# A change to a kernel

A Trainium2 kernel in Tile for eight cores. Each change is traced through the code before it is run; then its result is given, and at the end why.

## The inputs

From the reference program:

~~~python
kernel_name = 'mk_seq_postln_d1_jaxref_r8_c134c4'
~~~

The reference program's inputs, by name, type and shape, before any split over the cores:

~~~text
L0_attn_x: bfloat16 [4, 512, 256]
L0_attn_w_q: bfloat16 [256, 2048]
L0_attn_b_q: bfloat16 [2048]
L0_attn_w_down: bfloat16 [256, 64]
L0_attn_b_down: bfloat16 [64]
L0_attn_w_up: bfloat16 [64, 1024]
L0_attn_b_up: bfloat16 [1024]
L0_attn_w_o: bfloat16 [2048, 256]
L0_attn_b_o: bfloat16 [256]
L0_attn_qn_w: bfloat16 [128]
L0_attn_kn_w: bfloat16 [128]
L0_attn_gate_w: bfloat16 [16, 128, 128]
L0_attn_gate_b: bfloat16 [16, 128]
L0_ffn_w1: bfloat16 [1024, 256]
L0_ffn_b1: bfloat16 [1024]
L0_ffn_w2: bfloat16 [256, 1024]
L0_ffn_b2: bfloat16 [256]
~~~

## The kernel

This version passes the check below.

~~~python
import math
import numpy as np
import ml_dtypes
from concourse import bass, mybir
F32 = mybir.dt.float32
BF16 = mybir.dt.bfloat16
I32 = mybir.dt.int32
ACT = mybir.ActivationFunctionType
ALU = mybir.AluOpType
AX = mybir.AxisListType
H, KV, D, T, NQ, C = 16, 4, 128, 512, 256, 256
KCOL = [0, 256, 448, 576, 640]
QOFF = [0, 64, 128, 192]
def input_shard_spec():
    return {"L0_attn_x": (("core_a", "core_b"), None, None)}
def _bf(a):
    return np.ascontiguousarray(a).astype(ml_dtypes.bfloat16)
def _tables():
    pos = np.arange(T, dtype=np.float64)
    inv = 1.0 / 10000.0 ** (np.arange(0, D, 2, dtype=np.float64) / D)
    j = np.arange(D) // 2
    ang = inv[(2 * j) % 64][:, None] * pos[None, :]
    cos = np.cos(ang)
    sgn = np.where(np.arange(D) % 2 == 0, 1.0, -1.0)[:, None]
    sin = np.sin(ang) * sgn
    ktab = np.concatenate([cos, sin], 1)
    start = 2.0 ** (-2.0 ** (-(math.log2(H) - 3)))
    slopes = [start * start ** i for i in range(H)]
    i = np.arange(NQ)
    kk = np.arange(128)
    dist = 2 * i[None, :] - kk[:, None]
    alibi = np.stack([np.where(dist >= -1, np.exp(-s * np.maximum(dist, -1)), 0.0) for s in slopes], 1)
    par_tabs = []
    for par in range(2):
        q = 2 * i + par
        k = np.arange(T)
        caus = np.where(k[None, :] <= q[:, None], 0.0, -1e30)
        eye = (k[None, :] == q[:, None]).astype(np.float64)
        par_tabs.append(np.concatenate(
            [caus[:128, :256], caus[128:], eye[:128, :256], eye[128:],
             cos[:, par::2], sin[:, par::2]], 1))
    ptab = np.stack(par_tabs)
    swap = np.zeros((128, 128))
    swap[np.arange(128), np.arange(128) ^ 1] = 1.0
    msel = np.zeros((128, 128))
    mdup = np.zeros((128, 128))
    for p in range(128):
        msel[p if p < 64 else (p - 64) ^ 1, p] = 1.0
        mdup[p % 64, p] = 1.0
        mdup[64 + p % 64, p] = 1.0
    misc = np.concatenate([np.eye(128), swap, msel, mdup], 1)
    sw64 = np.arange(64) ^ 1
    ksel = np.concatenate([cos[:64], sin[sw64]], 0)
    qsel = np.stack([np.concatenate([cos[:64, par::2], sin[sw64][:, par::2]], 0) for par in range(2)])
    oneh = np.zeros((16, 16, 128))
    for a in range(16):
        oneh[a, a, :] = 1.0
    return ktab, alibi, ptab, misc, oneh, ksel, qsel
def kernel(tc, ins, outs):
    nc = tc.nc
    x = ins["L0_attn_x"]
    g = {k.replace("L0_attn_", "").replace("L0_ffn_", "f_"): v for k, v in ins.items()}
    out = outs[0]
    ktab_n, alibi_n, ptab_n, misc_n, oneh_n, ksel_n, qsel_n = _tables()
    ktab_d = nc.inline_tensor(_bf(ktab_n), name="c_ktab")
    alibi_d = nc.inline_tensor(_bf(alibi_n), name="c_alibi")
    ptab_d = nc.inline_tensor(_bf(ptab_n), name="c_ptab")
    misc_d = nc.inline_tensor(_bf(misc_n), name="c_misc")
    oneh_d = nc.inline_tensor(_bf(oneh_n), name="c_oneh")
    ksel_d = nc.inline_tensor(np.ascontiguousarray(ksel_n, dtype=np.float32), name="c_ksel")
    qsel_d = nc.inline_tensor(np.ascontiguousarray(qsel_n, dtype=np.float32), name="c_qsel")
    pid = nc.partition_id()
    par = pid % 2
    import contextlib
    es = contextlib.ExitStack()
    with es:
        cst = es.enter_context(tc.sbuf_pool(name="cst", bufs=1))
        wk = es.enter_context(tc.sbuf_pool(name="wk", bufs=2))
        pbig = es.enter_context(tc.psum_pool(name="pbig", bufs=2))
        psm = es.enter_context(tc.psum_pool(name="psm", bufs=3))
        def big(name):
            return pbig.tile([128, 4, 256], F32, name=name, tag="big")
        def sm(name, shape, dt=F32):
            return psm.tile(shape, dt, name=name, tag="sm")
        ones = cst.tile([128, 512], BF16, name="ones")
        nc.vector.memset(ones[:].bitcast(F32), float(np.array([0x3F803F80], np.uint32).view(np.float32)[0]))
        keep = psm.tile([128, 512], F32, name="sums", tag="keep", bufs=1)
        def warm(n, dst=None):
            for _ in range(n):
                nc.tensor.matmul(keep[:, 64:512] if dst is None else dst, ones[:, 0:128], ones[:, 0:448], start=True, stop=True)
        ET = mybir.EngineType
        with tc.manual_schedule(engines={ET.PE, ET.Activation, ET.Pool}):
            wqsel = cst.tile([128, 3, 128], BF16, name="wqsel")
            nc.vector.memset(wqsel[:, 2, :], 0.0)
            xt = cst.tile([128, 4, C], BF16, name="xt")
            nc.sync.dma_start(out=xt[:], in_=x[0].rearrange("(n p) c -> p n c", p=128))
            misc = cst.tile([128, 4, 128], BF16, name="misc")
            nc.scalar.dma_start(out=misc[:], in_=misc_d[:, :].rearrange("p (a b) -> p a b", a=4))
            xq = cst.tile([128, 2, C], BF16, name="xq")
            nc.gpsimd.dma_start(out=xq[:], in_=x[0].rearrange("(t p two) c -> two p t c", two=2, p=128)[bass.ds(par, 1)].squeeze(0))
            wdn = cst.tile([128, 2, 64], BF16, name="wdn")
            nc.sync.dma_start(out=wdn[:], in_=g["w_down"][:, :].rearrange("(n p) c -> p n c", p=128))
            bdn = cst.tile([64, 1], BF16, name="bdn")
            nc.scalar.dma_start(out=bdn[:], in_=g["b_down"][:].unsqueeze(1))
            wup = cst.tile([65, 1024], BF16, name="wup")
            nc.sync.dma_start(out=wup[0:64, :], in_=g["w_up"][:, :])
            nc.scalar.dma_start(out=wup[64:65, :], in_=g["b_up"][:].unsqueeze(0))
            nw = cst.tile([128, 2], BF16, name="nw")
            nc.gpsimd.dma_start(out=nw[:, 1:2], in_=g["kn_w"][:].unsqueeze(1))
            nc.gpsimd.dma_start(out=nw[:, 0:1], in_=g["qn_w"][:].unsqueeze(1))
            wq_r = g["w_q"][:, :].rearrange("(n p) c -> p n c", p=128)
            nc.sync.dma_start(out=wqsel[:, 0:2, 0:64], in_=wq_r[:, :, 0:64])
            nc.scalar.dma_start(out=wqsel[0:1, 2, 0:64], in_=g["b_q"][0:64].unsqueeze(0))
            nc.scalar.preload_act_table(ACT.Sqrt)
            kself = cst.tile([128, T], F32, name="kself")
            nc.sync.dma_start(out=kself[:], in_=ksel_d[:, :])
            qself = cst.tile([128, NQ], F32, name="qself", tag="qself")
            nc.gpsimd.dma_start(out=qself[:], in_=qsel_d[bass.ds(par, 1), :, :].squeeze(0))
            ptab = cst.tile([128, 2048], BF16, name="ptab")
            nc.gpsimd.dma_start(out=ptab[:, 0:768], in_=ptab_d[bass.ds(par, 1), :, 0:768].squeeze(0))
            wq = cst.tile([128, 2, 2048], BF16, name="wq", tag="wq")
            bq = cst.tile([128, 2048], BF16, name="bq", tag="bq")
            nc.vector.memset(bq[:].bitcast(F32), 0.0)
            nc.sync.dma_start(out=wq[:, :, 0:512], in_=wq_r[:, :, 0:512])
            nc.sync.dma_start(out=bq[0:1, :], in_=g["b_q"][:].unsqueeze(0))
            ktab = cst.tile([128, 2, T], BF16, name="ktab")
            nc.sync.dma_start(out=ktab[:], in_=ktab_d[:, :].rearrange("p (a b) -> p a b", a=2))
            for c4 in range(1, 4):
                nc.sync.dma_start(out=wq[:, :, c4 * 512:(c4 + 1) * 512], in_=wq_r[:, :, c4 * 512:(c4 + 1) * 512])
            nc.gpsimd.dma_start(out=ptab[:, 768:2048], in_=ptab_d[bass.ds(par, 1), :, 768:2048].squeeze(0))
            oneh = cst.tile([16, 16, 128], BF16, name="oneh")
            nc.sync.dma_start(out=oneh[:], in_=oneh_d[:, :, :])
            w1 = cst.tile([128, 8, C], BF16, name="w1")
            w2 = cst.tile([128, 2, 1024], BF16, name="w2")
            alibi = cst.tile([128, H, 256], BF16, name="alibi", tag="alibi")
            gw = cst.tile([128, H, D], BF16, name="gw")
            wo = cst.tile([128, H, C], BF16, name="wo")
            gbr = cst.tile([16, 128], BF16, name="gbr")
            rows = cst.tile([128, 1536], BF16, name="rows")
            def late_loads():
                nc.vector.memset(w1[0:1, 0, 0:1], 0.0)
                nc.sync.dma_start(out=w1[:], in_=g["f_w1"][:, :].rearrange("(n p) c -> p n c", p=128))
                nc.sync.dma_start(out=w2[:], in_=g["f_w2"][:, :].rearrange("(n p) c -> p n c", p=128))
                nc.sync.dma_start(out=alibi[:], in_=alibi_d[:, :, :])
                nc.sync.dma_start(out=gw[:], in_=g["gate_w"][:, :, :].rearrange("h d e -> d h e"))
                nc.sync.dma_start(out=gbr[:], in_=g["gate_b"][:, :])
                nc.sync.dma_start(out=wo[:], in_=g["w_o"][:, :].rearrange("(h p) c -> p h c", p=128))
                nc.sync.dma_start(out=rows[0:1, 0:1024], in_=g["f_b1"][:].unsqueeze(0))
                nc.sync.dma_start(out=rows[0:1, 1024:1280], in_=g["f_b2"][:].unsqueeze(0))
                nc.sync.dma_start(out=rows[0:1, 1280:1536], in_=g["b_o"][:].unsqueeze(0))
            ident = misc[:, 0, :]
            swap = misc[:, 1, :]
            cb = cst.tile([128, 4], F32, name="cb")
            nc.vector.memset(cb[:, 0:1], -30.0)
            nc.vector.memset(cb[:, 1:2], 1e-6)
            nc.vector.memset(cb[:, 2:3], 1e-5)
            neg30, eps6, eps5, junk = cb[:, 0:1], cb[:, 1:2], cb[:, 2:3], cb[:, 3:4]
            onesf = cst.tile([128, 128], F32, name="onesf")
            nc.vector.memset(onesf[:], 1.0)
            lat = cst.tile([65, T], BF16, name="lat")
            nc.vector.memset(lat[64:65, :], 1.0)
            v1 = cst.tile([128, 4, KV, 129], BF16, name="v1")
            nc.gpsimd.memset(v1[:, :, :, 128:129], 1.0)
            def touch(func, dep):
                nc.scalar.activation(junk, dep, func, scale=0.0)
            def swapped(dst, src):
                d = dst.rearrange("p (j two) -> p j two", two=2)
                v = src.rearrange("p (j two) -> p j two", two=2)
                nc.gpsimd.tensor_copy(out=d[:, :, 0], in_=v[:, :, 1])
                nc.gpsimd.tensor_copy(out=d[:, :, 1], in_=v[:, :, 0])
            wsel = cst.tile([65, 128], BF16, name="wsel")
            nc.gpsimd.tensor_copy(out=wsel[:, 0:64], in_=wup[:, 0:64])
            swapped(wsel[:, 64:128], wup[:, 0:64])
            mdupf = cst.tile([128, 128], F32, name="mdupf")
            nc.gpsimd.tensor_copy(out=mdupf[:], in_=misc[:, 3, :])
            for c in range(3):
                swapped(wqsel[:, c, 64:128], wqsel[:, c, 0:64])
            nc.gpsimd.memset(rows[:].bitcast(F32), 0.0)
            warm(8)
            xT = cst.tile([128, 2, T], BF16, name="xT")
            xTp = sm("xTp", [128, 2, T], BF16)
            for c in range(2):
                for n in range(4):
                    nc.tensor.transpose(xTp[:, c, n * 128:(n + 1) * 128], xt[:, n, c * 128:(c + 1) * 128], ident)
                nc.vector.tensor_copy(out=xT[:, c, :], in_=xTp[:, c, :])
            warm(2)
            lat_lo = cst.tile([64, T], BF16, name="lat_lo")
            latp = sm("latp", [64, T])
            for c in range(2):
                nc.tensor.matmul(latp[:], wdn[:, c, :], xT[:, c, :], start=(c == 0), stop=(c == 1))
            nc.vector.tensor_scalar(lat[0:64, :], latp[:], bdn[:], None, ALU.add)
            nc.vector.scalar_tensor_tensor(lat_lo[:], latp[:], bdn[:], lat[0:64, :], ALU.add, ALU.subtract)
            xqT = cst.tile([128, 2, NQ], BF16, name="xqT")
            xqTp = sm("xqTp", [128, 2, NQ], BF16)
            for n in range(2):
                for c in range(2):
                    nc.tensor.transpose(xqTp[:, c, n * 128:(n + 1) * 128], xq[:, n, c * 128:(c + 1) * 128], ident)
            nc.vector.tensor_copy(out=xqT[:], in_=xqTp[:])
            idf = cst.tile([128, 128], F32, name="idf")
            nc.vector.tensor_copy(out=idf[:], in_=ident)
            krr = cst.tile([128, KV, 2, T], BF16, name="krr")
            kw = cst.tile([128, 2, T], BF16, name="kw", tag="kw")
            ssk = cst.tile([128, 16], F32, name="ssk")
            rks = cst.tile([128, 16], F32, name="rks")
            rk = cst.tile([128, 16], F32, name="rk")
            ssq = keep[:, 0:32].rearrange("p (a b) -> p a b", a=2)
            sskp = keep[:, 32:48]
            nwsp = keep[:, 48:50]
            ksb = cst.tile([128, KV, T], BF16, name="ksb", tag="ksb")
            ksq = {}
            def k_sq(kv):
                q = wk.tile([128, T], BF16, name="sqk", bufs=4)
                if kv == 0:
                    nc.scalar.activation(q[:], kp01v[:, 0:512], ACT.Square)
                else:
                    nc.gpsimd.tensor_tensor(q[:], ksb[:, kv, :], ksb[:, kv, :], ALU.mult)
                ksq[kv] = q
            def k_sumsq(kv):
                for K in range(4):
                    nc.tensor.matmul(sskp[:, kv * 4 + K:kv * 4 + K + 1], ksq[kv][:, K * 128:(K + 1) * 128], ones[:, 0:1], start=True, stop=True)
            def k_norm(kvs):
                sl = slice(kvs[0] * 4, kvs[-1] * 4 + 4)
                nc.scalar.activation(ssk[:, sl], sskp[:, sl], ACT.Sqrt, bias=eps6, scale=1.0 / D)
                nc.vector.reciprocal(rk[:, sl], ssk[:, sl])
                nc.vector.tensor_scalar(rks[:, sl], rk[:, sl], 1.0 / (30.0 * math.sqrt(D)), None, ALU.mult)
            kb = {}
            def k_tab(kv):
                b1 = wk.tile([128, T], BF16, name="kb1", bufs=4)
                b2 = wk.tile([128, T], BF16, name="kb2", bufs=4)
                nc.gpsimd.tensor_tensor(b1[:], ksb[:, kv, :], kw[:, 0, :], ALU.mult)
                nc.gpsimd.tensor_tensor(b2[:], ksb[:, kv, :], kw[:, 1, :], ALU.mult)
                kb[kv] = (b1, b2)
            def k_rope(kv):
                b1, b2 = kb[kv]
                for j, (u, w) in enumerate([(b1, b2), (b2, b1)]):
                    r1 = sm("r1", [128, T])
                    nc.tensor.matmul(r1[:], ident, u[:], start=True, stop=False)
                    nc.tensor.matmul(r1[:], swap, w[:], start=False, stop=True)
                    if kv < 4:
                        nc.scalar.copy(krr[:, kv, j, :], r1[:])
                    else:
                        nc.vector.tensor_copy(out=krr[:, kv, j, :], in_=r1[:])
            qsa = cst.tile([128, 16, NQ], BF16, name="qsa", tag="qsa")
            qss = [qsa[:, 4 * i:4 * i + 4, :] for i in range(4)]
            qps, sqs = {}, {}
            def q_mm(kv):
                qp = big("qp")
                for h in range(4):
                    hc = slice((kv * 4 + h) * 128, (kv * 4 + h + 1) * 128)
                    for c in range(2):
                        nc.tensor.matmul(qp[:, h, :], wq[:, c, hc], xqT[:, c, :], start=(c == 0), stop=False)
                    nc.tensor.matmul(qp[:, h, :], bq[:, hc], ones[:, 0:256], start=False, stop=True)
                qps[kv] = qp
            def q_out(kv):
                nc.scalar.copy(qss[kv], qps[kv][:])
            def q_sq(kv):
                sq = wk.tile([128, 4, NQ], BF16, name="sq")
                nc.vector.tensor_tensor(sq[:], qss[kv], qss[kv], ALU.mult)
                sqs[kv] = sq
            def q_sumsq(kv):
                for h in range(4):
                    for t in range(2):
                        hh = kv * 4 + h
                        nc.tensor.matmul(ssq[:, t, hh:hh + 1], sqs[kv][:, h, t * 128:(t + 1) * 128], ones[:, 0:1], start=True, stop=True)
            rqTs = []
            def q_rms(half):
                sd = wk.tile([128, 2, 8], F32, name="sdq")
                nc.scalar.activation(sd[:], ssq[:, :, half * 8:half * 8 + 8], ACT.Sqrt, bias=eps6, scale=1.0 / D)
                rq = wk.tile([128, 2, 8], F32, name="rq")
                nc.vector.reciprocal(rq[:], sd[:])
                return rq
            def q_rT(rq):
                rqT = wk.tile([8, 256], BF16, name="rqT")
                rqTp = sm("rqTp", [8, 256])
                for t in range(2):
                    nc.tensor.transpose(rqTp[:, t * 128:(t + 1) * 128], rq[:, t, :], idf[:])
                nc.vector.tensor_copy(out=rqT[:], in_=rqTp[:])
                rqTs.append(rqT)
            def v_proj(K):
                vp = sm("vp", [128, 4, 128])
                nc.tensor.matmul(vp[:], lat[:, K * 128:(K + 1) * 128], wup[:, 512:1024], start=True, stop=True)
                nc.scalar.copy(v1[:, K, :, 0:128], vp[:])
            warm(1)
            kzp = sm("kzp", [128, T])
            nc.tensor.matmul(kzp[:], wsel[:], lat[:], start=True, stop=False)
            kp23 = big("kp23")
            kp23v = kp23[:].rearrange("p a b -> p (a b)")
            for kv in (2, 3):
                nc.tensor.matmul(kp23v[:, (kv - 2) * 512:(kv - 1) * 512], wup[:, kv * 128:(kv + 1) * 128], lat[:], start=True, stop=True)
            v_proj(0)
            nc.tensor.matmul(kzp[:], wsel[0:64, :], lat_lo[:], start=False, stop=True)
            kp01 = big("kp01")
            kp01v = kp01[:].rearrange("p a b -> p (a b)")
            nc.tensor.matmul(kp01v[:, 0:512], wup[:, 0:128], lat[:], start=True, stop=False)
            nc.tensor.matmul(kp01v[:, 0:512], wup[0:64, 0:128], lat_lo[:], start=False, stop=True)
            nc.tensor.matmul(kp01v[:, 512:1024], wup[:, 128:256], lat[:], start=True, stop=True)
            nc.tensor.matmul(nwsp, misc[:, 2, :], nw[:], start=True, stop=True)
            q0p = sm("q0p", [128, NQ])
            for c in range(2):
                nc.tensor.matmul(q0p[:], wqsel[:, c, :], xqT[:, c, :], start=(c == 0), stop=False)
            nc.tensor.matmul(q0p[:], wqsel[:, 2, :], ones[:, 0:256], start=False, stop=True)
            nc.scalar.copy(ksb[:, 2:4, :].rearrange("p a b -> p (a b)"), kp23v)
            v_proj(1)
            k_sq(0)
            nc.scalar.copy(ksb[:, 0:2, :].rearrange("p a b -> p (a b)"), kp01v)
            nws = cst.tile([128, 2], F32, name="nws")
            nc.vector.tensor_copy(out=nws[:], in_=nwsp)
            zq = cst.tile([128, NQ], F32, name="zq")
            nc.vector.scalar_tensor_tensor(zq[:], q0p[:], nws[:, 0:1], qself[:], ALU.mult, ALU.mult)
            kz = cst.tile([128, T], F32, name="kz")
            nc.vector.scalar_tensor_tensor(kz[:], kzp[:], nws[:, 1:2], kself[:], ALU.mult, ALU.mult)
            q_mm(0)
            k_sq(2)
            k_sq(3)
            k_sumsq(0)
            k_norm([0])
            qrp = sm("qrp", [128, NQ])
            nc.tensor.matmul(qrp[:], mdupf[:], zq[:], start=True, stop=True)
            rkd = wk.tile([128, 4, 128], F32, name="rkd", bufs=1)
            nc.vector.tensor_tensor(rkd[:], idf[:].unsqueeze(1).to_broadcast([128, 4, 128]), rk[:, 0:4].unsqueeze(2).to_broadcast([128, 4, 128]), ALU.mult)
            qrd = cst.tile([128, NQ], F32, name="qrd")
            nc.vector.tensor_copy(out=qrd[:], in_=qrp[:])
            nc.vector.tensor_scalar(kw[:], ktab[:], nw[:, 1:2], None, ALU.mult)
            late_loads()
            sel = []
            W = [256, 512]
            CO = [0, 256]
            rb0 = cst.tile([128, T], F32, name="rb0")
            def sel_rb():
                rb0p = sm("rb0p", [128, T])
                nc.tensor.matmul(rb0p[:], onesf[:], rkd[:].rearrange("p a b -> p (a b)"), start=True, stop=True)
                nc.scalar.copy(rb0[:], rb0p[:])
            def sel_scores():
                spb = big("spb")
                for t in range(2):
                    w = W[t]
                    sp = spb[:, 2 * t:2 * t + 2, :].rearrange("p a b -> p (a b)")[:, 0:w]
                    nc.tensor.matmul(sp, qrd[:, t * 128:(t + 1) * 128], kz[:, 0:w], start=True, stop=False)
                    nc.tensor.matmul(sp, ident, ptab[:, CO[t]:CO[t] + w], start=False, stop=True)
                for t in range(2):
                    w = W[t]
                    s = cst.tile([128, w], F32, name=f"s_{t}")
                    nc.vector.tensor_tensor(s[:], spb[:, 2 * t:2 * t + 2, :].rearrange("p a b -> p (a b)")[:, 0:w], rb0[:, 0:w], ALU.mult)
                    sel.append(s)
            work = [cst.tile([128, W[t]], F32, name=f"work_{t}") for t in range(2)]
            m8 = [cst.tile([128, 8], F32, name=f"m8_{t}") for t in range(2)]
            def topk_steps():
                for r in range(8):
                    for t in range(2):
                        nc.vector.max(m8[t][:], (sel[t] if r == 0 else work[t])[:])
                    yield
                    if r < 7:
                        for t in range(2):
                            nc.vector.match_replace(work[t][:], m8[t][:], (sel[t] if r == 0 else work[t])[:], -3e38)
                        yield
            tk = topk_steps()
            def topk(n):
                for _ in range(n):
                    next(tk, None)
            sab = cst.tile([128, 4], F32, name="sab")
            wthr = cst.tile([128, 2, 2], F32, name="wthr")
            def w_abs(wi, c):
                w = [w1, w2][wi]
                neg = wk.tile([128, 1024], BF16, name="wabs", bufs=1)
                nc.scalar.activation(neg[:], w[:].rearrange("p a b -> p (a b)")[:, c * 1024:(c + 1) * 1024], ACT.Abs, accum_out=sab[:, wi * 2 + c:wi * 2 + c + 1])
            q_out(0)
            q_sq(0)
            k_tab(0)
            k_sq(1)
            q_mm(1)
            q_out(1)
            q_sq(1)
            k_tab(1)
            k_tab(2)
            k_tab(3)
            q_mm(2)
            q_out(2)
            q_sq(2)
            q_sumsq(0)
            q_mm(3)
            q_sumsq(1)
            rq01 = q_rms(0)
            k_sumsq(2)
            k_sumsq(3)
            k_sumsq(1)
            k_norm([1, 2, 3])
            q_out(3)
            q_sq(3)
            qw = cst.tile([128, 2, NQ], BF16, name="qw")
            nc.vector.tensor_scalar(qw[:], ptab[:, 1536:2048].rearrange("p (a b) -> p a b", a=2), nw[:, 0:1], None, ALU.mult)
            q_rT(rq01)
            q_sumsq(2)
            sel_rb()
            v_proj(2)
            aa, es_, ths, rbs, qns = {}, {}, {}, {}, {}
            def q_bcast(kv):
                rbs[kv] = []
                for hp in range(2):
                    rbp = sm("rbp", [128, 2, NQ])
                    for h in range(2):
                        nc.tensor.matmul(rbp[:, h, :], oneh[0:8, kv % 2 * 4 + hp * 2 + h, :], rqTs[kv // 2][:], start=True, stop=True)
                    rbs[kv].append(rbp)
            def q_norm(kv):
                qn = wk.tile([128, 4, NQ], BF16, name="qn")
                for hp in range(2):
                    nc.vector.tensor_tensor(qn[:, hp * 2:hp * 2 + 2, :], rbs[kv][hp][:], qss[kv][:, hp * 2:hp * 2 + 2, :], ALU.mult)
                a1 = wk.tile([128, 4, NQ], BF16, name="a1", bufs=4)
                a2 = wk.tile([128, 4, NQ], BF16, name="a2", bufs=4)
                nc.vector.tensor_tensor(a1[:], qn[:], qw[:, 0:1, :].to_broadcast([128, 4, NQ]), ALU.mult)
                (nc.gpsimd if kv == 1 else nc.vector).tensor_tensor(a2[:], qn[:], qw[:, 1:2, :].to_broadcast([128, 4, NQ]), ALU.mult)
                aa[kv] = (a1, a2)
            def score(kv, part):
                a1, a2 = aa[kv]
                if part == 0 and kv not in es_:
                    es_[kv] = wk.tile([128, 4, 640], BF16, name="e", bufs=4)
                scp = big("scp")
                flat = scp[:].rearrange("p a b -> p (a b)")
                views = {}
                for K in [(0,), (1,), (2, 3)][part]:
                    n = 256 - 64 * K
                    if K < 2:
                        view = scp[:, :, 0:n]
                    else:
                        view = flat[:, (K - 2) * 512:(K - 2) * 512 + 4 * n].rearrange("p (h q) -> p h q", h=4)
                    for j, a in enumerate([a1, a2]):
                        hs = 2 if K < 2 else 4
                        for hp in range(0, 4, hs):
                            nc.tensor.matmul(view[:, hp:hp + hs, :], krr[:, kv, j, K * 128:(K + 1) * 128], a[:, hp:hp + hs, QOFF[K]:], start=(j == 0), stop=(j == 1))
                    views[K] = view
                for K, view in views.items():
                    nc.scalar.activation(es_[kv][:, :, KCOL[K]:KCOL[K + 1]], view, ACT.Tanh, scale=rks[:, kv * 4 + K:kv * 4 + K + 1])
            def expo(kv):
                e = es_[kv]
                for c0, c1 in [(0, 256), (256, 640)]:
                    nc.scalar.activation(e[:, :, c0:c1], e[:, :, c0:c1], ACT.Exp, bias=neg30, scale=30.0)
            def weigh(kv, eng=None):
                e = es_[kv]
                for K in range(4):
                    n = 256 - 64 * K
                    (nc.gpsimd if eng is None or (eng == "split" and K == 0) else nc.vector).tensor_tensor(e[:, :, KCOL[K]:KCOL[K + 1]], e[:, :, KCOL[K]:KCOL[K + 1]], alibi[:, kv * 4:kv * 4 + 4, 0:n], ALU.mult)
            maskT = cst.tile([128, 640], BF16, name="maskT")
            mb = maskT[:].unsqueeze(1).to_broadcast([128, 4, 640])
            terns = {}
            def w_thr():
                sabp = sm("sabp", [128, 4])
                nc.tensor.matmul(sabp[:], onesf[:], sab[:], start=True, stop=True)
                nc.vector.tensor_reduce(wthr[:, 1, :], sabp[:].rearrange("p (a b) -> p a b", a=2), AX.X, ALU.add)
                nc.vector.tensor_scalar(wthr[:, 0, :], wthr[:, 1, :], 0.5 / (1024 * 256), 0.5e-8, ALU.mult, ALU.max)
                nc.vector.tensor_scalar(wthr[:, 1, :], wthr[:, 0, :], -1.0, None, ALU.mult)
            def w_tern(wi):
                wf = [w1, w2][wi][:].rearrange("p a b -> p (a b)")
                neg = wk.tile([128, 2048], BF16, name="wneg", bufs=2)
                nc.vector.tensor_scalar(neg[:], wf, wthr[:, 1, wi:wi + 1], None, ALU.is_lt)
                nc.vector.tensor_scalar(wf, wf, wthr[:, 0, wi:wi + 1], None, ALU.is_gt)
                (nc.gpsimd if wi == 0 else nc.vector).tensor_tensor(wf, wf, neg[:], ALU.subtract)
                terns[wi] = wf
            def w_trans(wi, half):
                tern = terns[wi]
                tp = sm("wtp", [128, 1024], BF16)
                for b in range(8):
                    if wi == 0:
                        blk = tern[:, b * 256 + half * 128:b * 256 + half * 128 + 128]
                    else:
                        fb = half * 4 + b // 2
                        eh = b % 2
                        blk = tern[:, eh * 1024 + fb * 128:eh * 1024 + fb * 128 + 128]
                    nc.tensor.transpose(tp[:, b * 128:(b + 1) * 128], blk, ident)
                if (wi, half) == (1, 0):
                    nc.vector.tensor_copy(out=wT[wi][:, half * 1024:(half + 1) * 1024], in_=tp[:])
                else:
                    nc.scalar.copy(wT[wi][:, half * 1024:(half + 1) * 1024], tp[:])
            def mask():
                mTp = sm("mTp", [128, 768], BF16)
                mq = []
                for t in range(2):
                    thr = cst.tile([128, 1], F32, name=f"thr_{t}")
                    nc.vector.tensor_scalar(thr[:], m8[t][:, 7:8], -1e20, None, ALU.max)
                    mq.append(thr)
                for t in range(2):
                    m = cst.tile([128, W[t]], BF16, name=f"mq_{t}")
                    nc.vector.scalar_tensor_tensor(m[:], sel[t][:], mq[t][:], ptab[:, 768 + CO[t]:768 + CO[t] + W[t]], ALU.is_ge, ALU.max)
                    mq[t] = m
                for mcol, (t, K) in enumerate([(0, 0), (1, 0), (0, 1), (1, 1), (1, 2), (1, 3)]):
                    nc.tensor.transpose(mTp[:, mcol * 128:(mcol + 1) * 128], mq[t][:, K * 128:(K + 1) * 128], ident)
                nc.vector.tensor_copy(out=maskT[:, 0:256], in_=mTp[:, 0:256])
                nc.vector.tensor_copy(out=maskT[:, 256:576], in_=mTp[:, 320:640])
                nc.vector.tensor_copy(out=maskT[:, 576:640], in_=mTp[:, 704:768])
            yrs, yns, yTs, gps, gts, ygs, dens = {}, {}, {}, {}, {}, {}, {}
            rdA = cst.tile([128, KV, 8], F32, name="rdA")
            den = {}
            def a_mask(kv, eng=None):
                (eng or nc.vector).tensor_tensor(es_[kv][:], es_[kv][:], mb, ALU.mult)
            def a_av(kv):
                p = es_[kv]
                yp = big("yp")
                ya = yp[:].rearrange("p (t a) b -> p t (a b)", t=2)[:, :, 0:387].rearrange("p t (h d) -> p t h d", h=3)
                yb = sm("yb", [128, 2, 129])
                for half in range(2):
                    for t in range(2):
                        for h in range(4):
                            for K in [range(1 + 2 * t), [1 + 2 * t]][half]:
                                q0 = max(QOFF[K], t * 128)
                                c0 = KCOL[K] + q0 - QOFF[K]
                                m = t * 128 + 128 - q0
                                dst = ya[128 - m:, t, h, :] if h < 3 else yb[128 - m:, t, :]
                                nc.tensor.matmul(dst, p[:, h, c0:c0 + m], v1[:, K, kv, :], start=(K == 0 and (h == 0 or (h == 3 and t == 0))), stop=(half == 1), skip_group_check=True)
                yrs[kv] = (ya, yb[:])
            def a_norm(kv):
                ya, yb = yrs[kv]
                rd = rdA[:, kv, :].rearrange("p (t h) -> p t h", t=2)
                nc.vector.reciprocal(rd[:, :, 0:3], ya[:, :, :, 128])
                nc.vector.reciprocal(rd[:, :, 3], yb[:, :, 128])
                yn = wk.tile([128, 2, 4, 128], BF16, name="yn")
                nc.vector.tensor_tensor(yn[:, :, 0:3, :], ya[:, :, :, 0:128], rd[:, :, 0:3].unsqueeze(3).to_broadcast([128, 2, 3, 128]), ALU.mult)
                nc.vector.tensor_tensor(yn[:, :, 3, :], yb[:, :, 0:128], rd[:, :, 3:4].to_broadcast([128, 2, 128]), ALU.mult)
                yns[kv] = yn
            def a_tr(kv):
                yTp = sm("yTp", [128, 4, 256], BF16)
                for t in range(2):
                    for h in range(4):
                        nc.tensor.transpose(yTp[:, h, t * 128:(t + 1) * 128], yns[kv][:, t, h, :], ident)
                yT = wk.tile([128, 4, 256], BF16, name="yT")
                nc.scalar.copy(yT[:], yTp[:])
                yTs[kv] = yT
            def a_gate(kv, fill=0):
                gp = big("gp")
                gt = wk.tile([128, 4, 256], BF16, name="gt", tag="sq")
                for _ in range(fill):
                    nc.tensor.matmul(gp[:, 0:2, :], ones[:, 0:128], ones[:], start=True, stop=True)
                for h in range(4):
                    nc.tensor.matmul(gp[:, h, :], gw[:, kv * 4 + h, :], yTs[kv][:, h, :], start=True, stop=True)
                for h in range(4):
                    hh = kv * 4 + h
                    nc.scalar.activation(gt[:, h, :], gp[:, h, :], ACT.Sigmoid, bias=gbT[:, hh:hh + 1])
                gts[kv] = gt
            def a_yg(kv):
                yg = wk.tile([128, 4, 256], BF16, name="yg")
                nc.vector.tensor_tensor(yg[:], gts[kv][:], yTs[kv][:], ALU.mult)
                ygs[kv] = yg
            def a_out(kv):
                for t in range(2):
                    for h in range(4):
                        nc.tensor.matmul(oacc[:, t, :], ygs[kv][:, h, t * 128:(t + 1) * 128], wo[:, kv * 4 + h, :],
                                         start=False, stop=(kv == 3 and h == 3), skip_group_check=True)
            q_bcast(0)
            q_norm(0)
            k_rope(0)
            q_sumsq(3)
            rq23 = q_rms(1)
            touch(ACT.Exp, ssk[:, 15:16])
            sel_scores()
            v_proj(3)
            score(0, 0)
            q_bcast(1)
            q_norm(1)
            score(0, 1)
            k_rope(1)
            score(0, 2)
            q_rT(rq23)
            expo(0)
            weigh(0)
            score(1, 0)
            q_bcast(2)
            q_norm(2)
            score(1, 1)
            k_rope(2)
            score(1, 2)
            expo(1)
            weigh(1)
            score(2, 0)
            q_bcast(3)
            q_norm(3)
            gbT = cst.tile([128, 16], F32, name="gbT")
            gbp = sm("gbp", [128, 16], BF16)
            nc.tensor.transpose(gbp[:], gbr[:], ident[0:16, 0:16])
            nc.vector.tensor_copy(out=gbT[:], in_=gbp[:])
            score(2, 1)
            k_rope(3)
            score(2, 2)
            expo(2)
            weigh(2)
            score(3, 0)
            warm(5)
            score(3, 1)
            warm(9)
            score(3, 2)
            warm(3)
            expo(3)
            topk(20)
            mask()
            touch(ACT.Sigmoid, es_[3][:, 3, 639:640])
            warm(5)
            oacc = psm.tile([128, 2, 256], F32, name="oacc", tag="keep", bufs=1)
            for t in range(2):
                nc.tensor.matmul(oacc[:, t, :], ident, xq[:, t, :], start=(t == 0), stop=False, skip_group_check=True)
                nc.tensor.matmul(oacc[:, t, :], ones[:, 0:128], rows[:, 1280:1536], start=False, stop=False, skip_group_check=True)
            wTa = cst.tile([128, 2, 2048], BF16, name="wTa", tag="qsa")
            wT = [wTa[:, 0, :], wTa[:, 1, :]]
            w1T = wT[0].rearrange("p (c f) -> p c f", c=2)
            w2T = wT[1].rearrange("p (f e) -> p f e", f=8)
            w_abs(0, 0)
            w_abs(0, 1)
            w_abs(1, 0)
            w_abs(1, 1)
            weigh(3)
        with tc.manual_schedule(engines={ET.PE, ET.Activation, ET.Pool, ET.DVE}):
            a_mask(0)
            a_av(0)
            a_mask(1)
            a_norm(0)
            a_av(1)
            a_mask(3, nc.gpsimd)
            a_mask(2)
            a_norm(1)
            a_tr(0)
            a_av(2)
            a_gate(0)
            a_norm(2)
            a_tr(1)
            w_thr()
            a_yg(0)
            a_av(3)
            a_gate(1)
            a_tr(2)
            a_norm(3)
            w_tern(0)
            a_yg(1)
            okc = cst.tile([128, 1], F32, name="okc")
            okb = cst.tile([128, KV, 8], F32, name="okb")
            nc.vector.tensor_scalar(okb[:], rdA[:], 1e30, None, ALU.is_le)
            nc.vector.tensor_reduce(okc[:], okb[:].rearrange("p a b -> p (a b)"), AX.X, ALU.add)
            a_out(0)
            a_gate(2)
            w_tern(1)
            a_tr(3)
            a_out(1)
            a_yg(2)
            a_gate(3)
            okp = sm("okp", [1, 1])
            nc.tensor.matmul(okp[:], okc[:], onesf[:, 0:1], start=True, stop=True)
            oki = cst.tile([1, 1], I32, name="oki")
            nc.vector.tensor_copy(out=oki[:], in_=okp[:])
            a_out(2)
            w_trans(0, 0)
            w_trans(0, 1)
            a_yg(3)
            touch(ACT.Sqrt, gts[3][:, 3, 255:256])
            w_trans(1, 0)
            a_out(3)
            mine = cst.tile([128, 512], BF16, name="mine")
            def finish():
                def ln_stats(srcs, nm, eps):
                    mv = wk.tile([128, 2, 2], F32, name=nm + "_mv")
                    for t in range(2):
                        st = wk.tile([128, 6], F32, name=nm + "_st")
                        nc.vector.bn_stats(st[:], srcs[t])
                        nc.vector.bn_aggr(mv[:, t, :], st[:])
                    sd = wk.tile([128, 2, 2], F32, name=nm + "_sd")
                    nc.scalar.activation(sd[:, 0, :], mv[:, :, 1], ACT.Sqrt, bias=eps)
                    nc.vector.reciprocal(sd[:, 1, :], sd[:, 0, :])
                    return mv, sd
                hps = []
                for half in range(2):
                    hp = big("hp")
                    hps.append(hp)
                    for f4 in range(4):
                        f = half * 4 + f4
                        nc.tensor.matmul(hp[:, f4, :], rows[:, f * 128:(f + 1) * 128], ones[:, 0:256], start=(f4 % 2 == 0), stop=False, skip_group_check=True)
                x1 = cst.tile([128, 2, 256], F32, name="x1")
                x1T = cst.tile([128, 2, 256], BF16, name="x1T")
                mv, sd = ln_stats([oacc[:, 0, :], oacc[:, 1, :]], "ln1", eps5)
                touch(ACT.Gelu, sd[:, 0, 0:1])
                w_trans(1, 1)
                fill = sm("fill", [128, 512])
                warm(3, fill[:, 0:448])
                x1Tp = sm("x1Tp", [128, 2, 256])
                for t in range(2):
                    nc.vector.tensor_scalar(x1[:, t, :], oacc[:, t, :], mv[:, t, 0:1], sd[:, 1, t:t + 1], ALU.subtract, ALU.mult)
                    for c in range(2):
                        nc.tensor.transpose(x1Tp[:, c, t * 128:(t + 1) * 128], x1[:, t, c * 128:(c + 1) * 128], idf[:])
                nc.vector.tensor_copy(out=x1T[:], in_=x1Tp[:])
                ops = [sm("op", [128, 256])]
                nc.tensor.matmul(ops[0][:], ones[:, 0:128], rows[:, 1024:1280], start=True, stop=False)
                nc.tensor.matmul(ops[0][:], idf[:], x1[:, 0, :], start=False, stop=False)
                hT = cst.tile([128, 8, 256], BF16, name="hT", tag="bq")
                for half in range(2):
                    hp = hps[half]
                    for f4 in range(4):
                        f = half * 4 + f4
                        for c in range(2):
                            nc.tensor.matmul(hp[:, f4, :], w1T[:, c, f * 128:(f + 1) * 128], x1T[:, c, :], start=False, stop=(c == 1), skip_group_check=True)
                    nc.scalar.activation(hT[:, half * 4:half * 4 + 4, :], hp[:], ACT.Gelu)
                touch(ACT.Sqrt, hT[:, 7, 255:256])
                ops.append(sm("op", [128, 256]))
                nc.tensor.matmul(ops[1][:], ones[:, 0:128], rows[:, 1024:1280], start=True, stop=False)
                nc.tensor.matmul(ops[1][:], idf[:], x1[:, 1, :], start=False, stop=False)
                for f0 in (0, 4):
                    for t in range(2):
                        for f in range(f0, f0 + 4):
                            nc.tensor.matmul(ops[t][:], hT[:, f, t * 128:(t + 1) * 128], w2T[:, f, :], start=False, stop=(f == 7))
                for t in range(2):
                    st = wk.tile([128, 6], F32, name="ln2_st")
                    mv = wk.tile([128, 2], F32, name="ln2_mv")
                    sd = wk.tile([128, 2], F32, name="ln2_sd")
                    nc.vector.bn_stats(st[:], ops[t][:])
                    nc.vector.bn_aggr(mv[:], st[:])
                    nc.scalar.activation(sd[:, 0:1], mv[:, 1:2], ACT.Sqrt, bias=eps5)
                    nc.vector.reciprocal(sd[:, 1:2], sd[:, 0:1])
                    nc.vector.tensor_scalar(mine[:, t * 256:(t + 1) * 256], ops[t][:], mv[:, 0:1], sd[:, 1:2], ALU.subtract, ALU.mult)
            safe = nc.values_load(oki[0:1, 0:1], engines=[ET.PE, ET.Activation, ET.DVE, ET.Pool], min_val=0, max_val=4096)
        with tc.If(safe == 4096, preferred_fallthrough_block=True) as cmp:
            with tc.manual_schedule(engines={ET.PE, ET.Activation, ET.Pool}):
                finish()
        with cmp.Else():
            start = 2.0 ** (-2.0 ** (-(math.log2(H) - 3)))
            dist = cst.tile([128, NQ], F32, name="dist", tag="qself")
            nc.gpsimd.iota(dist[:], pattern=[[2, NQ]], base=0, channel_multiplier=-1, allow_small_or_imprecise_dtypes=True)
            nc.vector.tensor_scalar(dist[:], dist[:], -1.0, None, ALU.max)
            pen = cst.tile([128, 640], BF16, name="pen", tag="kw")
            nc.vector.tensor_scalar(pen[:], maskT[:], -1.0, 1e30, ALU.add, ALU.mult)
            uu = cst.tile([128, 1024], F32, name="uu", tag="ksb")
            u, rmax = uu[:, 0:640], uu[:, 640:896]
            ur = cst.tile([128, 640], F32, name="ur")
            for t in range(2):
                nc.tensor.matmul(oacc[:, t, :], ident, xq[:, t, :], start=(t == 0), stop=False, skip_group_check=True)
                nc.tensor.matmul(oacc[:, t, :], ones[:, 0:128], rows[:, 1280:1536], start=False, stop=False, skip_group_check=True)
            for kv in range(KV):
                for part in range(3):
                    score(kv, part)
                e = es_[kv]
                for h in range(4):
                    slope = start * start ** (kv * 4 + h)
                    for K in range(4):
                        ks = slice(KCOL[K], KCOL[K + 1])
                        nc.vector.scalar_tensor_tensor(u[:, ks], dist[:, 0:256 - 64 * K], -slope / 30.0, e[:, h, ks], ALU.mult, ALU.add)
                    nc.vector.tensor_tensor(u[:], u[:], pen[:], ALU.add)
                    nc.gpsimd.partition_all_reduce(ur[:], u[:], 128, bass.bass_isa.ReduceOp.max)
                    nc.vector.tensor_copy(out=rmax[:], in_=ur[:, 0:NQ])
                    for K in range(1, 4):
                        nc.vector.tensor_tensor(rmax[:, QOFF[K]:], rmax[:, QOFF[K]:], ur[:, KCOL[K]:KCOL[K + 1]], ALU.max)
                    for K in range(4):
                        ks = slice(KCOL[K], KCOL[K + 1])
                        nc.vector.tensor_tensor(u[:, ks], e[:, h, ks], rmax[:, QOFF[K]:], ALU.subtract)
                    nc.scalar.activation(e[:, h, :], u[:], ACT.Exp, scale=30.0)
                weigh(kv, nc.vector)
                a_mask(kv)
                a_av(kv)
                a_norm(kv)
                a_tr(kv)
                a_gate(kv)
                a_yg(kv)
                a_out(kv)
            touch(ACT.Sqrt, gts[3][:, 3, 255:256])
            finish()
        every = [cst.tile([128, 8, 256], BF16, name=f"every{t}", tag=["wq", "alibi"][t]) for t in range(2)]
        ov = out[:, :, :].rearrange("b (t p two) c -> t p b (two c)", two=2, p=128)
        with tc.collective(replica_groups=[list(range(8))], shared_outs=[every[0][:], every[1][:]], sems=2) as cc:
            for t in range(2):
                cc.remote_dma_broadcast_einops(every[t][:], mine[:, t * 256:(t + 1) * 256], remote_sem=cc.sems[t], repeat="R p c -> S p R c")
            for t in range(2):
                cc.wait_inc(cc.sems[t], 16, acquire=[every[t][:]])
                (nc.sync if t == 0 else nc.scalar).dma_start(out=ov[t], in_=every[t][:].rearrange("p (b two) c -> p b (two c)", two=2))
~~~

## The check

Each version is built for the chip and then run in the instruction-level simulator with its race detector on. The run must end, and the outputs must be finite and agree with the reference within bounds. A version can fail by a data race, a semaphore race, a deadlock, NaN or inf, wrong values, a read of memory that it has not written, or a refusal by the build. The simulator fills memory that was never written with NaN and refuses most reads of bytes that still belong to an earlier tile. Tile gives a tile its slot at its first write; tiles of one tag take their slots in the order in which the code first writes them, while other ready work may be reordered; a deadlock over slots is found when the kernel is built.

## Change 1, to the kernel above

~~~diff
--- before.py
+++ after.py
@@ -452,7 +452,7 @@
                 neg = wk.tile([128, 2048], BF16, name="wneg", bufs=2)
                 nc.vector.tensor_scalar(neg[:], wf, wthr[:, 1, wi:wi + 1], None, ALU.is_lt)
                 nc.vector.tensor_scalar(wf, wf, wthr[:, 0, wi:wi + 1], None, ALU.is_gt)
-                (nc.gpsimd if wi == 0 else nc.vector).tensor_tensor(wf, wf, neg[:], ALU.subtract)
+                nc.gpsimd.tensor_tensor(wf, wf, neg[:], ALU.subtract)
                 terns[wi] = wf
             def w_trans(wi, half):
                 tern = terns[wi]
@@ -465,7 +465,7 @@
                         eh = b % 2
                         blk = tern[:, eh * 1024 + fb * 128:eh * 1024 + fb * 128 + 128]
                     nc.tensor.transpose(tp[:, b * 128:(b + 1) * 128], blk, ident)
-                if (wi, half) == (1, 0):
+                if wi == 1:
                     nc.vector.tensor_copy(out=wT[wi][:, half * 1024:(half + 1) * 1024], in_=tp[:])
                 else:
                     nc.scalar.copy(wT[wi][:, half * 1024:(half + 1) * 1024], tp[:])
@@ -520,7 +520,10 @@
                     for h in range(4):
                         nc.tensor.transpose(yTp[:, h, t * 128:(t + 1) * 128], yns[kv][:, t, h, :], ident)
                 yT = wk.tile([128, 4, 256], BF16, name="yT")
-                nc.scalar.copy(yT[:], yTp[:])
+                if kv == 3:
+                    nc.vector.tensor_copy(out=yT[:], in_=yTp[:])
+                else:
+                    nc.scalar.copy(yT[:], yTp[:])
                 yTs[kv] = yT
             def a_gate(kv, fill=0):
                 gp = big("gp")
@@ -583,6 +586,7 @@
             warm(5)
             score(3, 1)
             warm(9)
+            w_abs(0, 0)
             score(3, 2)
             warm(3)
             expo(3)
@@ -598,7 +602,6 @@
             wT = [wTa[:, 0, :], wTa[:, 1, :]]
             w1T = wT[0].rearrange("p (c f) -> p c f", c=2)
             w2T = wT[1].rearrange("p (f e) -> p f e", f=8)
-            w_abs(0, 0)
             w_abs(0, 1)
             w_abs(1, 0)
             w_abs(1, 1)
@@ -613,29 +616,29 @@
             a_mask(2)
             a_norm(1)
             a_tr(0)
+            w_thr()
             a_av(2)
             a_gate(0)
+            a_tr(1)
             a_norm(2)
-            a_tr(1)
-            w_thr()
+            w_tern(0)
+            a_av(3)
+            a_tr(2)
+            a_gate(1)
             a_yg(0)
-            a_av(3)
-            a_gate(1)
-            a_tr(2)
             a_norm(3)
-            w_tern(0)
+            a_gate(2)
+            a_tr(3)
+            a_out(0)
             a_yg(1)
             okc = cst.tile([128, 1], F32, name="okc")
             okb = cst.tile([128, KV, 8], F32, name="okb")
             nc.vector.tensor_scalar(okb[:], rdA[:], 1e30, None, ALU.is_le)
             nc.vector.tensor_reduce(okc[:], okb[:].rearrange("p a b -> p (a b)"), AX.X, ALU.add)
-            a_out(0)
-            a_gate(2)
+            a_gate(3)
+            a_yg(2)
+            a_out(1)
             w_tern(1)
-            a_tr(3)
-            a_out(1)
-            a_yg(2)
-            a_gate(3)
             okp = sm("okp", [1, 1])
             nc.tensor.matmul(okp[:], okc[:], onesf[:, 0:1], start=True, stop=True)
             oki = cst.tile([1, 1], I32, name="oki")
@@ -645,7 +648,6 @@
             w_trans(0, 1)
             a_yg(3)
             touch(ACT.Sqrt, gts[3][:, 3, 255:256])
-            w_trans(1, 0)
             a_out(3)
             mine = cst.tile([128, 512], BF16, name="mine")
             def finish():
@@ -670,7 +672,6 @@
                 x1T = cst.tile([128, 2, 256], BF16, name="x1T")
                 mv, sd = ln_stats([oacc[:, 0, :], oacc[:, 1, :]], "ln1", eps5)
                 touch(ACT.Gelu, sd[:, 0, 0:1])
-                w_trans(1, 1)
                 fill = sm("fill", [128, 512])
                 warm(3, fill[:, 0:448])
                 x1Tp = sm("x1Tp", [128, 2, 256])
@@ -690,6 +691,7 @@
                         for c in range(2):
                             nc.tensor.matmul(hp[:, f4, :], w1T[:, c, f * 128:(f + 1) * 128], x1T[:, c, :], start=False, stop=(c == 1), skip_group_check=True)
                     nc.scalar.activation(hT[:, half * 4:half * 4 + 4, :], hp[:], ACT.Gelu)
+                    w_trans(1, half)
                 touch(ACT.Sqrt, hT[:, 7, 255:256])
                 ops.append(sm("op", [128, 256]))
                 nc.tensor.matmul(ops[1][:], ones[:, 0:128], rows[:, 1024:1280], start=True, stop=False)
~~~

### Trace

1. Hunks in order.
   - `w_tern`: the subtract for `wi == 1` moves from DVE to Pool (SBUF `w2`, `wneg`).
   - `w_trans`: (1,1) evacuates on DVE instead of Activation (PSUM tag "sm", `wTa`).
   - `a_tr`: for `kv == 3` the write of `yT` moves from Activation to DVE (pool `wk`, tag "yT").
   - `w_abs(0, 0)` moves up to before `score(3, 2)` (`sab` column 0, `wabs`).
   - The second scheduled block is reordered: `w_thr`, `a_tr`, `w_tern`, `a_gate`, `a_yg`, `a_out`.
   - `w_trans(1, 0)` and `w_trans(1, 1)` leave their places and become `w_trans(1, half)` inside `finish`.

2. `w_tern` on Pool. The operands `wf` and `neg` are bf16 in SBUF, so the Trainium skill's bar on GpSimd touching PSUM is not involved. `wneg` has bufs=2 for two tiles, so no reuse arises. The transposes read `terns[1]` later, which is a dependency that Tile tracks.

3. `w_trans` on DVE reads a bf16 PSUM tile and writes SBUF, as (1,0) already did. A narrow read of PSUM is legal; only narrow writes are restricted.

4. `w_abs(0, 0)` earlier. `w1` is filled in `late_loads`, called well before. The four `sab` columns are still written before `w_thr`. `wabs` has bufs=1, and its writers are all on Activation in code order. This is harmless.

5. New order of the second block, for the tags whose slots rotate:
   a_av(0), a_norm(0), a_av(1), a_norm(1), a_tr(0), w_thr, a_av(2), a_gate(0), a_tr(1), a_norm(2), w_tern(0), a_av(3), a_tr(2), a_gate(1), a_yg(0), a_norm(3), a_gate(2), a_tr(3), a_out(0), a_yg(1), okb/okc, a_gate(3), a_yg(2), a_out(1), w_tern(1), okp/oki, a_out(2), w_trans(0, 0), w_trans(0, 1), a_yg(3), a_out(3).

6. Tag "big", two slots: yp0, yp1, yp2, gp0, yp3, gp1, gp2, gp3. yp2 needs a_norm(0), gp0 needs a_norm(1), and yp3 can follow a_norm(2) or the gate-0 sigmoids. gp2 can follow a_norm(3) or the gate-1 sigmoids. Each releaser is earlier in the code. No cycle comes from this tag.

7. Tag "yn", two slots: yn2 reuses yn0, read by a_tr(0); yn3 reuses yn1, read by a_tr(1). Both readers come earlier. Tag "sq": gt2 reuses gt0, whose last reader a_yg(0) precedes a_gate(2).

8. Tag "yT" comes from `wk` with bufs=2: `yT = wk.tile([128, 4, 256], BF16, name="yT")`. yT0 and yT1 take the two slots. The readers of each are the `a_gate` matmuls and `a_yg`, through `nc.vector.tensor_tensor(yg[:], gts[kv][:], yTs[kv][:], ALU.mult)`.

9. yT2: `a_tr(2)` now stands before `a_yg(0)`. Does that lock? Its write is `nc.scalar.copy` on Activation, and it waits for DVE's a_yg(0). On DVE, a_yg(0) stands behind a_norm(2) and the DVE part of w_tern(0), and needs gt0, whose sigmoids are earlier on Activation than the copy. Nothing there needs yT2, so the inversion resolves across engines.

10. yT3: `a_tr(3)` writes it by `nc.vector.tensor_copy(out=yT[:], in_=yTp[:])`, on DVE. At that point the slots hold yT1 and yT2. yT1 is free only after a_yg(1), and yT2 only after a_yg(2). Both are DVE instructions that the new code places after `a_tr(3)`.

11. Can DVE run a_yg(1) first? The block is `tc.manual_schedule(engines={ET.PE, ET.Activation, ET.Pool, ET.DVE})`, which names DVE, so its instructions are held to code order as its name says; the body of manual_schedule is not printed. The Trainium skill also gives VectorE a strict FIFO queue. The copy thus waits for a slot that only later instructions of its own queue release: a_yg(1) stands behind the copy, and the copy stands behind a_yg(1)'s release. In the old order a_yg(1) preceded a_tr(3), and the copy was on Activation.

12. Remaining: `w_trans(1, half)` in `finish`. "sm" then holds op0 and one wtp with one slot spare, and op1 follows. `w2T` is written for both halves before the `ops` matmuls that read it. Both branches call `finish`, so each writes it. wTa is first written by w_trans(0, 0), after the readers of `qsa`.

13. The one fault found is the slot cycle on tag "yT" between the DVE copy of yT3 and a_yg(1)/a_yg(2). It is independent of timing if DVE keeps code order, and it would be met when the build allots slots, before any run. The forecast is a deadlock.

Verdict before the run: it deadlocks (chance of passing: 6 in 100).

### Result

The version deadlocked.

~~~text
concourse.bass_interp.DeadlockException: Deadlock detected!
Tile every1_1885 (needed by I-1887, InstRemoteDMABroadcastHostgenTriggerAnt from kernel.py::759) is waiting for a slot of tag 'alibi' of pool 'cst' (bufs=1); all of that tag's slots are held by alibi_160.
Tile yT_960 (needed by I-961, InstTensorCopy from kernel.py::524) is waiting for a slot of tag 'yT' (without tag= or offset=, a tile's tag is its name) of pool 'wk' (bufs=2); all of that tag's slots are held by yT_876, yT_922.
If the tiles on a line above must be live at the same time, raise bufs= for their tag or give some of them another tag.
Core 0, ins I-971, InstTensorTensor from kernel.py::541 deadlocked waiting for instruction I-961, InstTensorCopy from kernel.py::524 to start in instruction I-971
Core 0, ins I-974, InstTensorScalarPtr from kernel.py::636 deadlocked waiting for instruction I-971, InstTensorTensor from kernel.py::541 to start in instruction I-974
Core 0, ins I-975, InstTensorReduce from kernel.py::637 deadlocked waiting for instruction I-974, InstTensorScalarPtr from kernel.py::636 to complete in instruction I-975
Core 0, ins I-978, InstMatmult from kernel.py::534 deadlocked waiting for instruction I-961, InstTensorCopy from kernel.py::524 to complete in instruction I-978
Core 0, ins I-979, InstMatmult from kernel.py::534 deadlocked waiting for instruction I-961, InstTensorCopy from kernel.py::524 to complete in instruction I-979
Core 0, ins I-979, InstMatmult from kernel.py::534 deadlocked waiting for instruction I-978, InstMatmult from kernel.py::534 to start in instruction I-979
Core 0, ins I-980, InstMatmult from kernel.py::534 deadlocked waiting for instruction I-978, InstMatmult from kernel.py::534 to start in instruction I-980
Core 0, ins I-981, InstMatmult from kernel.py::534 deadlocked waiting for instruction I-961, InstTen
~~~

## Trying a fix

Step 10 found this fault: yT_960 is yT3, held off by yT_876 (yT1) and yT_922 (yT2); I-971 is `a_yg(1)`, behind DVE copy I-961. `a_yg(1)` must precede `a_tr(3)`, which keeps that copy on DVE. The 'alibi' line likely follows from the stall.

~~~diff
--- before.py
+++ after.py
@@ -629,7 +629,7 @@
             a_norm(3)
             a_gate(2)
+            a_yg(1)
             a_tr(3)
             a_out(0)
-            a_yg(1)
             okc = cst.tile([128, 1], F32, name="okc")
             okb = cst.tile([128, KV, 8], F32, name="okb")
~~~

`a_yg(1)` needs only gt1 and yT1, both produced by earlier code, so DVE frees yT1 before the copy. yT2 still waits only for `a_yg(0)`. The later gt3, yg2, "sm" and "big" tiles have earlier releasers, and no space is added. The remaining risk is a second fault hidden in the reordered block or in the transposes inside `finish`; the recount finds none. Chance of passing: 88 in 100.

The patched version passed the check.

The run confirms that the cycle is gone for the check; the patched version was not run on a chip. The patch cures the fault and gives up the place of `a_yg(1)` behind `a_tr(3)`, so the copy of yT3 now stands behind it. "`a_yg(1)` must precede `a_tr(3)`" holds only with two slots: a third slot at the `yT = wk.tile(...)` line would also break the cycle. The run does not test the other hunks alone.

## Why change 1 failed

The rule that decides the case: where an engine keeps code order, a write on it cannot wait for a slot that only later instructions of that engine release. The second block lists `ET.DVE` in `manual_schedule`, so the cycle holds on every schedule. The kept order is read from that name and from the message. In the passing kernel `a_yg(1)` stood before `a_tr(3)`, and the copy ran on Activation.

On a chip. The build stops while the instructions are being ordered, so no program exists and nothing reaches a chip.

The trace in hindsight. The forecast was right. Steps 10 and 11 decided it, and the message confirms the tag and the wait between the two vector instructions. Step 9 is sound: yT2's copy is on Activation, while `a_yg(0)` on the vector engine needs nothing from it. Step 11 rested partly on the name of `manual_schedule`, whose body is not printed; the result settles that doubt. The other places (the Pool subtract, the moved `w_abs(0, 0)`, `w_trans(1, half)` in `finish`) are in the patched version unchanged, and that version as a whole passes the check.

To carry over. When tile writes and reads are reordered, or a copy moves to another engine, under a schedule that keeps code order, count the live tiles of its tag at that write. If the last reader of the tile to be displaced is on the same engine as the write, check that it stands earlier there; if it is on another engine, check that neither it nor anything ahead of it there waits for that write.
